# A change to a kernel

A Trainium2 kernel in Tile. Each change is traced through the code before it is run; then its result is given, and at the end why.

## The inputs

From the reference program:

~~~python
kernel_name = 'mk_sandwich_d1_jaxref_r4_7a4c79'
_drawn_inputs = setup_inputs
def setup_inputs(seed: int=0):
    np.random.seed(seed)
    _w = jnp.asarray
    def _L0_attn_setup():
        import jax, jax.numpy as jnp
        import numpy as np
        B, N, D = (8, 256, 256)
        H = 16
        HD = D // H
        key = jax.random.key(seed)
        ks = jax.random.split(key, 5)
        s = 0.02
        return {'x': jax.random.normal(ks[0], (B, N, D), dtype=jnp.float32), 'w_attn': jax.random.normal(ks[1], (D, 3 * D), dtype=jnp.float32) * s, 'b_attn': jnp.zeros((3 * D,), dtype=jnp.float32), 'w_proj': jax.random.normal(ks[2], (D, D), dtype=jnp.float32) * s, 'b_proj': jnp.zeros((D,), dtype=jnp.float32)}
    _L0_attn_in = _L0_attn_setup()
    def _L0_ffn_setup():
        import jax, jax.numpy as jnp
        import numpy as np
        D_IN, D_HID = (256, 1024)
        def _ternary(key, shape):
            return jax.random.randint(key, shape, -1, 2).astype(jnp.float32)
        def _tlin(x, w, s):
            return jnp.einsum('bsi,oi->bso', x, w) * s
        key = jax.random.key(seed)
        ks = jax.random.split(key, 12)
        inv = lambda fan: 1.0 / np.sqrt(fan).astype(np.float32)
        return {'x': jax.random.normal(ks[0], (4, 512, D_IN), dtype=jnp.float32), 'w1_w': _ternary(ks[1], (D_HID, D_IN)), 'w1_s': jax.random.uniform(ks[2], (D_HID,), dtype=jnp.float32) * inv(D_IN), 'w2_w': _ternary(ks[3], (D_HID, D_IN)), 'w2_s': jax.random.uniform(ks[4], (D_HID,), dtype=jnp.float32) * inv(D_IN), 'h1_w': _ternary(ks[5], (D_HID, D_HID)), 'h1_s': jax.random.uniform(ks[6], (D_HID,), dtype=jnp.float32) * inv(D_HID), 'h2_w': _ternary(ks[7], (D_HID, D_HID)), 'h2_s': jax.random.uniform(ks[8], (D_HID,), dtype=jnp.float32) * inv(D_HID), 'w3_w': _ternary(ks[9], (D_IN, D_HID)), 'w3_s': jax.random.uniform(ks[10], (D_IN,), dtype=jnp.float32) * inv(D_HID)}
    _L0_ffn_in = _L0_ffn_setup()
    _d = {'L0_attn_x': _L0_attn_in['x'], 'L0_attn_w_attn': _L0_attn_in['w_attn'], 'L0_attn_b_attn': _L0_attn_in['b_attn'], 'L0_attn_w_proj': _L0_attn_in['w_proj'], 'L0_attn_b_proj': _L0_attn_in['b_proj'], 'L0_ffn_w1_w': _L0_ffn_in['w1_w'], 'L0_ffn_w1_s': _L0_ffn_in['w1_s'], 'L0_ffn_w2_w': _L0_ffn_in['w2_w'], 'L0_ffn_w2_s': _L0_ffn_in['w2_s'], 'L0_ffn_h1_w': _L0_ffn_in['h1_w'], 'L0_ffn_h1_s': _L0_ffn_in['h1_s'], 'L0_ffn_h2_w': _L0_ffn_in['h2_w'], 'L0_ffn_h2_s': _L0_ffn_in['h2_s'], 'L0_ffn_w3_w': _L0_ffn_in['w3_w'], 'L0_ffn_w3_s': _L0_ffn_in['w3_s']}
    _x0 = _d['L0_attn_x']
    _d['L0_attn_x'] = jax.random.normal(jax.random.fold_in(jax.random.key(seed), 1), (1, 4096, 256), dtype=_x0.dtype)
    del _x0
    return _d
def setup_inputs(seed=0):
    import zlib
    import numpy as np
    out = dict(_drawn_inputs(seed))
    spreads = {'L0_attn_b_attn': (0.0, 0.1), 'L0_attn_b_proj': (0.0, 0.1)}
    factors = {}
    for name, (base, spread) in spreads.items():
        noise = np.random.default_rng([zlib.crc32(name.encode()), seed]).standard_normal(out[name].shape)
        drawn = base * np.exp(spread * noise) if base else spread * noise
        out[name] = jnp.asarray(drawn.astype(out[name].dtype))
    for name, factor in factors.items():
        out[name] = (out[name] * factor).astype(out[name].dtype)
    return out
~~~

## The kernel

This version passes the check below. Parts that the changes do not touch are left out, as marked.

~~~python
from collections import deque
from contextlib import ExitStack
from itertools import chain, cycle
import concourse.bass as bass
import concourse.tile as tile
from concourse import mybir
from concourse._compat import with_exitstack
from concourse.masks import make_identity
F32 = mybir.dt.float32
F32R = mybir.dt.float32r
AF = mybir.ActivationFunctionType
ALU = mybir.AluOpType
AX = mybir.AxisListType
PSUM = bass.MemoryType.PSUM
P = 128
QB = 512
NT = QB // P
# ... lines 18 to 23 stand in the diff
class Background:
    BESIDE, PE, ACT, HEAD = "beside", "pe", "act", "head"
# ... lines 26 to 31 stand in the diff
            self.beside()
            done = next(gen, False)
        return done
    def add(self, name, gen, size, products=0):
        self.work.append([name, gen, size, True, products])
    def run(self, job):
        job[2] = max(job[2] - 1, 0)
        job[4] -= job[3] == self.PE
        job[3] = self.piece(job[1])
        if job[3] is False:
            self.work.remove(job)
        return job[3] is not False
    def step(self):
        while self.work:
            if self.run(self.work[0]):
                return
    def pace(self, left):
        for _ in range(-(-sum(size for _, _, size, *_ in self.work) // left)):
            self.step()
    def beat(self, slack, places):
        crowded = sum(job[4] for job in self.work) > places
        acts = min(slack + 1, 3) if slack else int(crowded)
        clear = True
        for job in list(self.work):
            if job[3] == self.ACT:
                while acts and job[3] == self.ACT:
                    acts -= 1
                    self.run(job)
            elif job[3] == self.PE:
# ... lines 61 to 66 stand in the diff
    def finish(self, name=None):
        while self.work and (name is None or any(w[0] == name for w in self.work)):
            self.step()
@with_exitstack
def sandwich_kernel(
    ctx: ExitStack,
# ... lines 73 to 89 left out
):
    nc = tc.nc
    S, D = x.shape
    F = w1.shape[1]
    H = 16
    HD = D // H
    HW = 32
    VW = HD + 1
    G = H // 4
    NB = S // QB
    DC = D // P
    FC = F // P
    SCALE = HD ** -0.5
    const = ctx.enter_context(tc.tile_pool(name="const", bufs=1))
    lent = []
    xpool = ctx.enter_context(tc.tile_pool(name="xpool", bufs=3))
    scratch = ctx.enter_context(
        tc.tile_pool(name="scratch", bufs=1, space=bass.MemoryType.DRAM)
    )
    stat = ctx.enter_context(tc.tile_pool(name="stat", bufs=3))
    def rows(src, j):
        return src[j * QB : (j + 1) * QB, :].rearrange("(t p) d -> p t d", p=P)
# ... lines 112 to 114 left out
        return t
    x1 = [
        scratch.tile([QB, D], F32, tag=f"x1_{j}", name=f"x1_{j}") for j in range(NB)
# ... lines 118 to 130 stand in the diff
        for key, src in sources.items()
    }
    ident = const.tile([P, P], F32, tag="ident", name="ident")
    make_identity(nc, ident)
    nc.vector.tensor_reduce(
        other, ident.rearrange("p (h e) -> p e h", e=HW)[:, HD, :], AX.X, ALU.add
    )
    nc.vector.tensor_scalar(other, other, -1.0, 1.0, ALU.mult, ALU.add)
    neghalf = const.tile([P, NT], F32, tag="neghalf", name="neghalf")
# ... lines 140 to 177 left out
    pieces = ctx.enter_context(tc.tile_pool(name="pieces", bufs=1))
    def piece(tag, name, dtype=F32):
        return pieces.tile([P, QB], dtype, tag=tag, name=name)
# ... lines 181 to 186 left out
    for key, at in (("h1", 0), ("h2", FC)):
# ... lines 188 to 197 left out
    PREP, PROJECT, NORM = 26, 28, 12
    def project(j, room):
        last = j == NB - 1
# ... lines 201 to 203 left out
        heads = weighed[j].rearrange("g (h e) n -> (g h) e n", e=HW)
        nc.sync.dma_start(out=sums, in_=heads[:, HD, :].rearrange("h (a n) -> h a n", a=8))
        for _ in range(5 if 1 < j < NB - 1 else 3):
# ... lines 207 to 219 left out
        for _ in range(4):
# ... lines 221 to 228 left out
        for half in range(0, NT, 2):
# ... lines 230 to 259 left out
        if not last:
            for t in range(NT):
# ... lines 262 to 264 left out
                yield Background.ACT if t < NT - 1 else True
        rstd = (layernorm_rstd if last else rstd_of)(mv)
        for t in range(NT):
            (normalize if last else shift_and_scale)(
                y[:, t, :], y[:, t, :], mv, rstd, t, nc.gpsimd
            )
            nc.gpsimd.tensor_tensor(y[:, t, :], y[:, t, :], xj[:, t, :], ALU.add)
# ... lines 272 to 291 stand in the diff
            for _ in range(3):
                yield True
        else:
            xb[j] = early
        xj = xb[j]
        mv = stat.tile([P, NT, 2], F32, tag="mv", name=f"mvf_{j}")
        for t in range(NT):
            layernorm_stats(xj[:, t, :], mv, t)
            yield True
        rstd = layernorm_rstd(mv)
        xh = room.tokens(j)
        for t in range(NT):
            normalize(xh[:, t, :], xj[:, t, :], mv, rstd, t)
# ... lines 305 to 311 stand in the diff
                    pts[c][:, t * P : (t + 1) * P], xh[:, t, c * P : (c + 1) * P], ident
                )
        done(pts)
        yield True
    ALL_ENGINES = {
        mybir.EngineType.PE,
# ... lines 318 to 330 left out
    def attention(shared):
        xT0, W = [], {}
        if not shared:
            xb.clear()
            xb.update({j: load_block(j) for j in range(2)})
        with ExitStack() as actx:
            aw = actx.enter_context(tc.tile_pool(name="aw", bufs=1))
            kv = actx.enter_context(tc.tile_pool(name="kv", bufs=1))
            wk2 = actx.enter_context(tc.tile_pool(name="wk2", bufs=2))
# ... lines 340 to 357 stand in the diff
                    return [wk1.tile([P, DC, QB], F32, tag=t, name=f"{t}o_{j}") for t in ("o", "T")]
                def tokens(self, j):
                    return wk1.tile([P, NT, D], F32, tag="y", name=f"y_{j}")
            wqk = [piece(f"wqk{d}", f"wqk{d}") for d in range(DC)]
            for d in range(DC):
# ... lines 363 to 395 left out
                )
                return ones, identr, mask
            ones, identr, mask = (None,) * 3 if shared else constants()
# ... lines 399 to 405 stand in the diff
                for j in range(NB)
# ... lines 407 to 413 stand in the diff
                        ps,
                        lhsT=wqk[d][:, i * D + c * P : i * D + (c + 1) * P],
                        rhs=xTs[j][:, d, :],
                        start=(d == 0),
                        stop=(d == DC - 1),
# ... lines 419 to 447 left out
            def queries(j, g):
                qT[j, g] = [
                    load_rows(f"q{pr}", f"q{pr}_{j}_{g}", "q", j, 4 * g + 2 * pr) for pr in range(2)
                ]
            chunks = [(n, c) for n in range(G * NB) for c in range(n // G + 1)]
            RING = 2 * NB
            kT, asked = {}, [0]
            def keys(n, c):
                for pr in range(2):
                    kT[n, c, pr] = load_rows(
                        f"k{asked[0] % RING}_{pr}", f"k{n}_{c}_{pr}", "k", c, 4 * (n % G) + 2 * pr
# ... lines 459 to 465 stand in the diff
                        return
                    keys(*chunks[asked[0]])
                    if n >= 2 * G:
                        return
            xTs = {}
            def prep(j, engine=nc.gpsimd):
# ... lines 472 to 476 left out
                ahead = j < 2
# ... lines 478 to 506 left out
                lent.append(True)
                nc.scalar.copy(xT, ps)
                yield Background.PE
                for s in "kq":
                    for c in range(DC):
# ... lines 512 to 518 stand in the diff
                            nc.tensor.matmul(
                                ps[:, t, :],
                                lhsT=xT[:, c, (half + t) * P : (half + t + 1) * P],
                                rhs=wv[:, c, :],
                                start=(c == 0),
                                stop=(c == DC - 1),
                            )
                    lent.append(True)
                    nc.scalar.copy(
                        v_heads[:, half : half + 2, :, 0:HD],
                        ps.rearrange("p t (h d) -> p t h d", d=HD),
# ... lines 530 to 542 stand in the diff
                    mx = stat.tile([P, 4, NB], F32, tag="mx", name=f"mx_{j}_{g}_{t}")
                    for c in range(j + 1):
# ... lines 545 to 551 stand in the diff
                    self.diagonal = c == j
                def products(self):
                    j, g, t, c, pr = self.at
                    n = self.n
                    for i, ps in enumerate(self.ps.values()):
                        r = slice(i * P // 2, (i + 1) * P // 2)
                        nc.tensor.matmul(
                            ps[:, 0:n],
                            lhsT=qT[j, g][pr][r, t * P : (t + 1) * P],
                            rhs=kT[G * j + g, c, pr][r, 0:n],
                            start=True,
                            stop=True,
                        )
                def finish(self, hold=False):
                    j, g, t, c, pr = self.at
                    n = self.n
                    heads = list(self.ps.items())
                    if hold:
                        h, ps = heads.pop(0)
                        held = const.tile(
                            [P, QB], F32, tag=f"xT0{'hl'[c % 2]}", name=f"held_{j}_{g}_{t}_{c}"
# ... lines 573 to 580 stand in the diff
                                held[:, 0:n],
                                held[:, 0:n],
                                -3.0e38,
# ... lines 584 to 586 left out
                                accum_out=self.mx[:, h, c : c + 1],
# ... lines 588 to 606 left out
                    neg, mcol = self.neg, self.mcol
# ... lines 608 to 612 left out
                    high = stat.tile([P, NT, 4], F32R, tag="high", name=f"high_{j}_{g}")
                    nc.vector.tensor_copy(high, neg)
                    col = mcol.rearrange("p t (i pr e) -> p t pr i e", i=2, pr=2)
                    by_pair = [a.rearrange("p t (pr i) -> p t pr i", pr=2) for a in (neg, high)]
# ... lines 617 to 653 stand in the diff
                        nc.tensor.matmul(
                            ps[:, t * P : (t + 1) * P],
                            lhsT=self.mcol[:, t, :],
# ... lines 657 to 664 left out
            class ScoreUnit:
                def __init__(self, j, g, kt, pr, alone=False):
                    self.at = j, g, kt, pr
                    c, tt = divmod(kt, NT)
                    self.k = kT[G * j + g, c, pr][:, tt * P : (tt + 1) * P]
                    self.diagonal = c == j
                    self.q0 = tt * P if self.diagonal else 0
                    name = f"s_{j}_{g}_{kt}_{pr}"
                    if alone:
                        self.ps = [bank(f"{name}_{i}") for i in range(2)]
                    else:
                        both = ps_s.tile([P, 2, QB], F32, tag="s", name=name)
                        self.ps = [both[:, i, :] for i in range(2)]
                    self.sources = [p[:, None, :] for p in self.ps] if alone else [both]
                def products(self):
                    j, g, kt, pr = self.at
                    for m in range(1 if shared else 2):
                        for i in range(2):
                            r = slice(i * P // 2, (i + 1) * P // 2)
                            nc.tensor.matmul(
                                self.ps[i][:, self.q0 :],
                                lhsT=ones[pr][r, :] if m else self.k[r, :],
                                rhs=(mT[j, g] if m else qT[j, g][pr])[r, self.q0 :],
# ... lines 688 to 693 stand in the diff
                    e = ep.tile([P, 2, QB], F32, tag="e", name=f"e_{j}_{g}_{kt}_{pr}")
                    at = 0
                    for ps in self.sources:
                        n = ps.shape[1]
                        nc.scalar.activation(
# ... lines 699 to 705 stand in the diff
                        at = e[:, :, q0 : q0 + P]
                        nc.gpsimd.affine_select(
                            out=at,
                            in_=at,
                            compare_op=ALU.is_ge,
                            fill=0.0,
                            base=0,
                            pattern=[[0, 2], [1, P]],
                            channel_multiplier=-1,
                        )
                    return e
# ... lines 717 to 723 stand in the diff
                    if not self.queue or self.queue[0][0] > now:
# ... lines 725 to 730 stand in the diff
                        o = (4 * g + h) * VW
                        nc.tensor.matmul(
# ... lines 733 to 760 stand in the diff
            def halve_weights():
                places = [
                    (key, (slice(c * P, (c + 1) * P), slice(o, o + PW)))
                    for key, src in sources.items()
                    for c in range(src.shape[0] // P)
                    for o in range(0, src.shape[1], PW)
# ... lines 767 to 777 left out
                for n, (key, at) in enumerate(places):
# ... lines 779 to 783 left out
                    hi = wk2.tile([P, PW], F32R, tag="wh", name="wh")
                    nc.gpsimd.tensor_copy(hi, w)
                    nc.gpsimd.tensor_tensor(w, w, hi, ALU.subtract)
                    nc.gpsimd.tensor_scalar(w, w, 0.0, None, ALU.is_equal)
                    nc.gpsimd.tensor_tensor(fit, fit, w, ALU.mult)
# ... lines 789 to 803 stand in the diff
            def first_features(pts):
                xT0.extend(
                    const.tile([P, DC, QB], F32R, tag=f"xT0{p}", name=f"xT0{p}") for p in "hl"
                )
                for c in range(DC):
                    hi, lo = (t[:, c, :] for t in xT0)
                    nc.scalar.copy(hi, pts[c])
                    nc.vector.tensor_tensor(lo, pts[c], hi, ALU.subtract)
            items = [(j, g) for j in range(NB) for g in range(G)]
            count = [NT * (j + 1) for j, g in items]
            first = [sum(count[:n]) for n in range(len(items) + 1)]
            stream = (pair for item in items for pair in maxima(*item))
            rows_due = deque()
            def issue(unit, **how):
# ... lines 818 to 824 stand in the diff
                    rows_due.popleft()[1].to_rows()
            ahead, begun_pair, item = [], [], (0, 0)
            def unit_beside():
                j, g = item
                if not begun_pair and 1 <= j < NB - 1 and g < G - 1 and len(ahead) < NT:
                    begun_pair.extend(next(stream))
                    ahead.append(1)
                if begun_pair:
                    issue(MaxUnit(*begun_pair.pop(0)))
            values = Values()
            alone = cycle((False, False, True))
            issued = now = 0
# ... lines 837 to 845 left out
            nc.vector.tensor_tensor(bp, bp, ps, ALU.add)
            for j in range(2):
                work = prep(j, (nc.vector, nc.gpsimd)[j])
                while bg.piece(work) is not False:
                    pass
                if j == 0:
# ... lines 852 to 929 stand in the diff
            f1 = fctx.enter_context(tc.tile_pool(name="f1", bufs=1))
            f2 = fctx.enter_context(tc.tile_pool(name="f2", bufs=2))
            hp = fctx.enter_context(tc.tile_pool(name="hp", bufs=2 if halves else 3))
            ps_f = fctx.enter_context(tc.tile_pool(name="ps_f", bufs=6, space=PSUM))
            ps_t = fctx.enter_context(tc.tile_pool(name="ps_t", bufs=2, space=PSUM))
            fctx.enter_context(tc.manual_schedule(engines=ALL_ENGINES))
            def single(ap):
                return ap.bitcast(F32R) if halves else ap
# ... lines 938 to 943 stand in the diff
                    return [
                        t for i in range(parts, 3) for t in activations(DC, f"oi{i}_{parts}")
                    ]
# ... lines 947 to 952 left out
            room, bg = Room(), Background()
# ... lines 954 to 1031 left out
                    in_=y[:, ts, :],
                )
            for j in range(NB):
                xT = xTs[j]
# ... lines 1036 to 1043 stand in the diff
                    za, = linear("w1", [oc], xT, DC, f"za{parts}_{j}")
                    zb, = linear("w2", [oc], xT, DC, f"zb{parts}_{j}")
                    sl = f2.tile([P, QB], F32, tag="sl", name=f"sl{parts}_{j}_{oc}")
                    nc.scalar.activation(sl, za, AF.Silu, scale=s1[:, oc : oc + 1])
# ... lines 1048 to 1053 left out
                if j + 1 < NB:
                    norm = norm_block(j + 1, room, keep_features(j + 1), early)
# ... lines 1056 to 1091 left out
                for t, ps in chain(outputs(range(2), 2), *(outputs([t]) for t in range(2, NT))):
                    nc.vector.tensor_tensor(y[:, t, :], ps[:, 0:D], s3, ALU.mult)
                    layernorm_stats(y[:, t, :], mv, t)
                    if j == NB - 1:
                        one = slice(t, t + 1)
                        due.append((j, y, mv, one, layernorm_rstd(mv[:, one, :])))
                        while len(due) > (t < NT - 1):
                            leave(*due.pop(0))
# ... lines 1100 to 1111 stand in the diff
    import numpy as np
    import concourse.bacc as bacc
    from concourse.bass_utils import run_bass_kernel_spmd
# ... lines 1115 to 1129 left out
    args = [
        nc.dram_tensor(k, v.shape, mybir.dt.from_np(v.dtype), kind="ExternalInput").ap()
# ... lines 1132 to 1138 left out
~~~

## The check

Each version is built for the chip and then run in the instruction-level simulator with its race detector on. The run must end, and the outputs must be finite and agree with the reference within bounds. A version can fail by a data race, a semaphore race, a deadlock, NaN or inf, wrong values, a read of memory that it has not written, or a refusal by the build. The simulator fills memory that was never written with NaN and refuses most reads of bytes that still belong to an earlier tile. Tile gives a tile its slot at its first write; tiles of one tag take their slots in the order in which the code first writes them, while other ready work may be reordered; a deadlock over slots is found when the kernel is built. The race detector takes semaphore waits and drains, with what follows from them, as order. Queue order serves between TensorE's matmuls and transposes, except in the row-tile case below; on another engine it does not order a compute instruction's write after an earlier compute instruction's read, whatever the distance. It also counts as data races, when nothing orders them, two engines on one PSUM bank and 32-partition quadrant, reads included; two matmuls from different row tiles of one tiling mode into one bank and quadrant; and two Pool instructions in which different Q7 cores both read or both write the same 16 partitions, the cores being counted from each operand's start partition. A wait on an engine's compute instruction covers its earlier compute instructions. Most reads of SBUF or PSUM bytes last written under another tensor's name are refused, padding included.

## Change 1, to the kernel above

~~~diff
--- before.py
+++ after.py
@@ -18,6 +18,7 @@
 NEG = -1.0e30
 EPS = 1e-5
 LEAST = 2.0**-12
+RISE = 24.0
 LAG = 2
 EARLY = 2
 LEAD = 3
@@ -26,6 +27,7 @@
     def __init__(self, beside=lambda: None):
         self.work = deque()
         self.beside = beside
+        self.at = 0
     def piece(self, gen):
         done = next(gen, False)
         while done == self.BESIDE:
@@ -61,6 +63,21 @@
                 if clear and (slack or crowded):
                     self.run(job)
                     slack = crowded = 0
+            elif clear or job[3] != self.HEAD:
+                self.run(job)
+            clear = clear and not job[4]
+    def even(self, every):
+        self.at = (self.at + 1) % every
+        pe, act, clear = not self.at, True, True
+        for job in list(self.work):
+            if job[3] == self.ACT:
+                if act:
+                    act = False
+                    self.run(job)
+            elif job[3] == self.PE:
+                if clear and pe:
+                    pe = False
+                    self.run(job)
             elif clear or job[3] != self.HEAD:
                 self.run(job)
             clear = clear and not job[4]
@@ -118,13 +135,11 @@
     ]
     xb = {j: load_block(j) for j in range(2)}
     flag = ctx.enter_context(tc.tile_pool(name="flag", bufs=1)).tile(
-        [1, 1], mybir.dt.int32, tag="flag", name="flag"
+        [1, 2], mybir.dt.int32, tag="flag", name="flag"
     )
-    least, other, close = (ctx.enter_context(tc.tile_pool(name=n, bufs=1)).tile([P, m], F32, tag=n, name=n) for n, m in (("least", G * NB), ("other", 1), ("close", 1)))
-    distant = ctx.enter_context(tc.tile_pool(name="distant", bufs=1)).tile(
-        [1, 1], mybir.dt.int32, tag="distant", name="distant"
-    )
-    lows = scratch.tile([1, P], F32, tag="lows", name="lows")
+    checks = ctx.enter_context(tc.tile_pool(name="checks", bufs=1))
+    least = checks.tile([P, G * NB], F32, tag="least", name="least")
+    other = checks.tile([P, 1], F32, tag="other", name="other")
     sources = {"w1": w1, "w2": w2, "h1": h1, "h2": h2, "w3": w3}
     rounded = {
         key: scratch.tile(list(src.shape), F32, tag=f"r_{key}", name=f"r_{key}")
@@ -272,20 +287,6 @@
             yield True
         nc.sync.dma_start(out=rows(x1[j], 0), in_=y)
         yield True
-    def tell_distant():
-        nc.vector.tensor_reduce(close, least, AX.X, ALU.min)
-        nc.vector.tensor_scalar(close, close, LEAST, None, ALU.is_ge)
-        nc.vector.tensor_tensor(close, close, other, ALU.max)
-        yield True
-        nc.sync.dma_start(out=lows.rearrange("o p -> p o"), in_=close)
-        row = const.tile([1, P], F32, tag="row", name="row")
-        nc.sync.dma_start(out=row, in_=lows)
-        for _ in range(4):
-            yield True
-        total = stat.tile([1, 1], F32, tag="total", name="total")
-        nc.vector.tensor_reduce(total, row, AX.X, ALU.add)
-        nc.vector.tensor_scalar(distant, total, float(P), None, ALU.is_lt)
-        yield True
     def norm_block(j, room, done, early=None):
         if early is None:
             xb[j] = load_block(0, x1[j])
@@ -305,7 +306,7 @@
         yield True
         if early is not None:
             yield True
-        pts = [room.bank(f"ptf_{j}_{c}") for c in range(DC)]
+        pts = room.banks(f"ptf_{j}")
         for c in range(DC):
             for t in range(NT):
                 nc.tensor.transpose(
@@ -340,18 +341,27 @@
             wk1 = actx.enter_context(tc.tile_pool(name="wk1", bufs=1))
             qp = actx.enter_context(tc.tile_pool(name="qp", bufs=3))
             if shared:
-                top = actx.enter_context(tc.tile_pool(name="top", bufs=3))
+                top = actx.enter_context(tc.tile_pool(name="top", bufs=2))
             ep = actx.enter_context(tc.tile_pool(name="ep", bufs=5))
-            ps_s = actx.enter_context(tc.tile_pool(name="ps_s", bufs=2, space=PSUM))
+            ps_s = actx.enter_context(
+                tc.tile_pool(name="ps_s", bufs=3 if shared else 2, space=PSUM)
+            )
             ps_av = actx.enter_context(tc.tile_pool(name="ps_av", bufs=1, space=PSUM))
-            ps_m = actx.enter_context(tc.tile_pool(name="ps_m", bufs=3, space=PSUM))
+            ps_m = actx.enter_context(
+                tc.tile_pool(name="ps_m", bufs=1 if shared else 3, space=PSUM)
+            )
             def bank(name):
                 return ps_m.tile([P, 512], F32, tag="m", name=name)
             def two_banks(name):
                 return ps_s.tile([P, 2, QB], F32, tag="s", name=name)
             class Room:
                 def bank(self, name):
-                    return two_banks(name)[:, 0, :]
+                    return bank(name) if shared else two_banks(name)[:, 0, :]
+                def banks(self, name):
+                    if shared:
+                        both = two_banks(name)
+                        return [both[:, c, :] for c in range(DC)]
+                    return [self.bank(f"{name}_{c}") for c in range(DC)]
                 def block(self, j):
                     return xpool.tile([P, NT, D], F32, tag="x", name=f"x{j}")
                 def features(self, j):
@@ -399,7 +409,6 @@
             nc.scalar.dma_start(out=wp, in_=w_proj.rearrange("(c p) f -> p c f", p=P))
             nc.scalar.dma_start(out=bp, in_=b_proj.partition_broadcast(P))
             vb, qT, mT, shifts = [], {}, {}, {}
-            lead, WAIT = (4, 6) if shared else (LEAD, 4)
             halves_of = {
                 (s, j): scratch.tile([H, 2, 2, HD, QB], F32, tag=f"{s}_{j}", name=f"{s}_{j}")
                 for s in "kq"
@@ -407,7 +416,7 @@
             }
             def features(j, s, c, engine):
                 i = "qk".index(s)
-                ps = two_banks(f"p{s}_{j}_{c}")[:, 0, :]
+                ps = room.bank(f"p{s}_{j}_{c}")
                 for d in range(DC):
                     yield Background.BESIDE
                     nc.tensor.matmul(
@@ -459,7 +468,7 @@
                     )
                 asked[0] += 1
             def ask(n, kt):
-                while asked[0] < len(chunks) and chunks[asked[0]][0] <= n + 2:
+                while asked[0] < len(chunks) and chunks[asked[0]][0] <= n + (1 if shared else 2):
                     if asked[0] >= RING and chunks[asked[0] - RING] >= (n, (kt - 1) // NT):
                         return
                     if n >= 2 * G and kt % 2:
@@ -512,7 +521,7 @@
                         yield from features(j, s, c, engine)
                         yield Background.PE
                 for half in range(0, NT, 2):
-                    ps = two_banks(f"pv_{j}_{half}")[:, 0, :].rearrange("p (t f) -> p t f", t=2)
+                    ps = room.bank(f"pv_{j}_{half}").rearrange("p (t f) -> p t f", t=2)
                     for t in range(2):
                         yield Background.BESIDE
                         for c in range(DC):
@@ -530,13 +539,6 @@
                     )
                     yield Background.PE if half < NT - 2 else True
             def maxima(j, g):
-                if shared:
-                    mx = top.tile([P, 4 * NT * NB], F32, tag="mx_all", name=f"mx_{j}_{g}")
-                    for t in range(NT):
-                        for c in range(j + 1):
-                            n = QB if c < j else (t + 1) * P
-                            yield [(j, g, t, c, pr, n, mx) for pr in (1, 0)]
-                    return
                 mcol = mcols[g % 2]
                 neg = stat.tile([P, NT, 4], F32, tag="neg", name=f"neg_{j}_{g}")
                 for t in range(NT):
@@ -545,7 +547,7 @@
                         n = QB if c < j else (t + 1) * P
                         yield [(j, g, t, c, pr, n, mx, neg, mcol) for pr in (1, 0)]
             class MaxUnit:
-                def __init__(self, j, g, t, c, pr, n, mx, neg=None, mcol=None):
+                def __init__(self, j, g, t, c, pr, n, mx, neg, mcol):
                     self.at = j, g, t, c, pr
                     self.n, self.mx, self.neg, self.mcol = n, mx, neg, mcol
                     self.ps = {h: bank(f"pm_{j}_{g}_{t}_{c}_{h}") for h in (2 * pr, 2 * pr + 1)}
@@ -573,8 +575,6 @@
                         )
                         nc.scalar.copy(held[:, 0:n], ps[:, 0:n])
                         heads.append((h, held))
-                    if shared:
-                        return self.overall(heads, held if hold else None)
                     for h, ps in heads:
                         if not self.diagonal and hold and ps is held:
                             nc.vector.tensor_scalar(
@@ -617,37 +617,7 @@
                     nc.vector.tensor_copy(col[:, :, :, :, 0], by_pair[1])
                     nc.vector.tensor_tensor(col[:, :, :, :, 1], *by_pair, ALU.subtract)
                     return True
-                def overall(self, heads, held):
-                    j, g, t, c, pr = self.at
-                    mx, n = self.mx, self.n
-                    for h, ps in heads:
-                        at = 4 * (t * (j + 1) + c) + h
-                        if ps is held:
-                            nc.vector.tensor_scalar(
-                                ps[:, 0:n],
-                                ps[:, 0:n],
-                                -3.0e38,
-                                None,
-                                ALU.max,
-                                ALU.max,
-                                accum_out=mx[:, at : at + 1],
-                            )
-                        else:
-                            nc.vector.tensor_reduce(mx[:, at : at + 1], ps[:, 0:n], AX.X, ALU.max)
-                    if not (pr == 0 and self.diagonal and t == NT - 1):
-                        return False
-                    col = stat.tile([P, 1], F32, tag="col", name=f"col_{j}_{g}")
-                    nc.vector.tensor_reduce(col, mx[:, 0 : 4 * NT * (j + 1)], AX.X, ALU.max)
-                    nc.sync.dma_start(out=highest[j * G + g, :, None], in_=col)
-                    self.all = top.tile([P, P], F32, tag="all", name=f"all_{j}_{g}")
-                    nc.sync.dma_start(out=self.all, in_=highest[j * G + g].partition_broadcast(P))
-                    return True
                 def to_rows(self):
-                    if shared:
-                        j, g = self.at[:2]
-                        shift = shifts[j, g] = stat.tile([P, 1], F32, tag="shift", name=f"shift_{j}_{g}")
-                        nc.vector.tensor_reduce(shift, self.all, AX.X, ALU.max, negate=True)
-                        return
                     j, g = self.at[:2]
                     ps = two_banks(f"pmt_{j}_{g}")[:, 0, :]
                     for t in range(NT):
@@ -688,6 +658,14 @@
                                 start=(m == 0),
                                 stop=(shared or m == 1),
                             )
+                def maximum(self):
+                    both, out = self.sources[0], next(columns)
+                    if self.q0:
+                        nc.vector.tensor_reduce(out, both[:, :, self.q0 :], AX.XY, ALU.max)
+                    else:
+                        nc.vector.tensor_reduce(
+                            out, both.rearrange("p a n -> p (a n)"), AX.X, ALU.max
+                        )
                 def finish(self):
                     j, g, kt, pr = self.at
                     q0 = self.q0
@@ -699,7 +677,7 @@
                             e[:, at : at + n, q0:],
                             ps[:, :, q0:],
                             AF.Exp,
-                            **({"bias": shifts[j, g]} if shared else {}),
+                            **({"bias": shifts[j]} if shared else {}),
                         )
                         at += n
                     if self.diagonal:
@@ -717,7 +695,7 @@
             class Values:
                 def __init__(self):
                     self.queue = deque()
-                    self.av = None
+                    self.av = self.part = self.again = None
                 def add(self, j, g, kt, q0, es, now):
                     self.queue.append((now + LAG, j, g, kt, q0, es))
                 def step(self, now):
@@ -725,6 +703,7 @@
                         return
                     _, j, g, kt, q0, es = self.queue.popleft()
                     last = NT * (j + 1) - 1
+                    settled = shared and (j, g) == items[-1] and kt == NT * j - 1
                     if self.av is None:
                         self.av = ps_av.tile([P, QB], F32, tag="av", name=f"av_{j}_{g}")
                     for h in range(4):
@@ -733,28 +712,44 @@
                             self.av[h * HW : (h + 1) * HW, q0:],
                             lhsT=vb[kt // NT][:, kt % NT, o : o + HW],
                             rhs=es[h // 2][:, h % 2, q0:],
-                            start=(kt == 0),
-                            stop=(kt == last),
+                            start=(kt == 0 or kt == self.again),
+                            stop=(kt == last or settled),
                         )
+                    if settled:
+                        self.part = wk1.tile([P, QB], F32, tag="av_sb", name=f"part_{j}_{g}")
+                        nc.vector.tensor_copy(self.part, self.av)
+                        self.av, self.again = bank(f"av_{j}_{g}_rest"), kt + 1
+                        nc.vector.tensor_reduce(least[:, -1:], self.part, AX.X, ALU.min)
+                        nc.vector.tensor_reduce(close, least, AX.X, ALU.min)
+                        nc.vector.tensor_scalar(close, close, LEAST, None, ALU.is_ge)
+                        nc.vector.tensor_tensor(close, close, other, ALU.max)
                     if kt == last:
-                        av_sb = wk1.tile([P, QB], F32, tag="av_sb", name=f"av_sb_{j}_{g}")
-                        lent.append(True)
-                        nc.scalar.copy(av_sb, self.av)
+                        if self.part is None:
+                            av_sb = wk1.tile([P, QB], F32, tag="av_sb", name=f"av_sb_{j}_{g}")
+                            lent.append(True)
+                            nc.scalar.copy(av_sb, self.av)
+                        else:
+                            av_sb = self.part
+                            nc.vector.tensor_tensor(av_sb, av_sb, self.av, ALU.add)
                         self.av = None
                         nc.sync.dma_start(out=weighed[j][g], in_=av_sb)
-                        if shared:
+                        if shared and (j, g) != items[-1]:
                             at = j * G + g
                             nc.vector.tensor_reduce(
                                 least[:, at : at + 1], av_sb, AX.X, ALU.min
                             )
                         if g == G - 1 and j < NB - 1:
                             bg.add(("project", j), project(j, room), PROJECT, 2)
-            if shared:
-                highest = scratch.tile([G * NB, P], F32, tag="highest", name="highest")
-            else:
+            if not shared:
                 mcols = [aw.tile([P, NT, P], F32R, tag=f"mcol{i}", name=f"mcol{i}") for i in range(2)]
                 for mcol in mcols:
                     nc.gpsimd.memset(mcol.bitcast(F32), 0.0)
+            if shared:
+                run, within, close = (
+                    aw.tile([P, n], F32, tag=tag, name=tag)
+                    for n, tag in ((2, "run"), (NB, "within"), (1, "close"))
+                )
+                nc.gpsimd.memset(run, -3.0e38)
             PW = 256
             fit = aw.tile([P, PW], F32, tag="fit", name="fit")
             nc.gpsimd.memset(fit, 1.0)
@@ -789,15 +784,32 @@
                     done.append((key, at, hi))
                     yield True
                 store()
-            def count_low():
-                col = stat.tile([P, 1], F32, tag="col", name="col")
-                nc.vector.tensor_reduce(col, fit, AX.X, ALU.add)
-                ps = two_banks("pcol")[:, 0, :]
-                nc.tensor.transpose(ps[0:1, 0:P], col, ident)
-                total = stat.tile([1, 1], F32, tag="total", name="total")
-                nc.vector.tensor_reduce(total, ps[0:1, 0:P], AX.X, ALU.add)
-                nc.vector.tensor_scalar(flag, total, float(P * PW), None, ALU.is_lt)
-            bg = Background(lambda: unit_beside())
+            def rise_of(at, cols, name):
+                rise = stat.tile([P, cols.shape[1]], F32, tag="rise", name=name)
+                nc.vector.tensor_scalar(
+                    rise, cols, shifts[at], RISE, ALU.add, ALU.is_le
+                )
+                nc.vector.tensor_reduce(within[:, at : at + 1], rise, AX.X, ALU.min)
+            def next_shift(j):
+                nc.vector.tensor_reduce(run[:, 1:2], mxs[j][:, 0 : 6 * NT * (j + 1)], AX.X, ALU.max)
+                nc.vector.tensor_reduce(run[:, 0:1], run, AX.X, ALU.max)
+                spread(run[:, 0:1], j + 1)
+            def spread(col, j):
+                ps = bank(f"pshift_{j}")[:, 0:P]
+                nc.tensor.matmul(
+                    ps, lhsT=col.to_broadcast([P, P]), rhs=ident, start=True, stop=True
+                )
+                shifts[j] = aw.tile([P, 1], F32, tag=f"shift{j}", name=f"shift{j}")
+                nc.vector.tensor_reduce(shifts[j], ps, AX.X, ALU.max, negate=True)
+            def count_unfit():
+                good = stat.tile([P, 2], F32, tag="good", name="good")
+                nc.vector.tensor_reduce(good[:, 0:1], fit, AX.X, ALU.min)
+                nc.vector.tensor_reduce(good[:, 1:2], within, AX.X, ALU.min)
+                nc.vector.tensor_tensor(good[:, 1:2], good[:, 1:2], close, ALU.mult)
+                ps = bank("pgood")[0:1, 0:2]
+                nc.tensor.matmul(ps, lhsT=neghalf[:, 0:1], rhs=good, start=True, stop=True)
+                nc.vector.tensor_scalar(flag, ps, -0.5 * P, None, ALU.is_gt)
+            bg = Background((lambda: None) if shared else (lambda: unit_beside()))
             halving = halve_weights()
             actx.enter_context(tc.manual_schedule(engines=ALL_ENGINES))
             room = Room()
@@ -818,7 +830,7 @@
                 unit.products()
                 done = unit.finish(**how)
                 if done is True:
-                    rows_due.append((now + WAIT, unit))
+                    rows_due.append((now + 4, unit))
                 return done
             def rows_of(limit):
                 while rows_due and rows_due[0][0] <= limit:
@@ -852,78 +864,113 @@
                     for n in range(2):
                         queries(*items[n])
                         keys(*chunks[n])
-            while issued < first[1] + lead:
-                for args in next(stream):
-                    issue(MaxUnit(*args))
-                issued += 1
-            rows_of(now + WAIT)
-            for n, (j, g) in enumerate(items):
-                if n + 2 < len(items):
-                    queries(*items[n + 2])
-                if g == G - 1 and j < EARLY:
-                    bg.finish(("prep", j + 2))
-                if g == 1 and j > EARLY:
+            mxs = {}
+            for n, (j, g) in enumerate(items) if shared else ():
+                if n + 1 < len(items) and items[n + 1] not in qT:
+                    queries(*items[n + 1])
+                if g == 0:
+                    mxs[j] = top.tile([P, 2 * G * NT * (j + 1)], F32, tag="mx", name=f"mx_{j}")
+                    columns = iter(mxs[j][:, i : i + 1] for i in range(2 * G * NT * (j + 1)))
+                if g == 2 and j + 1 < NB:
                     bg.finish(("prep", j + 1))
-                if shared and (j, g) == (NB - 2, 1):
+                if (j, g) == (NB - 2, 1):
                     for key in ("w1", "w2"):
                         W[key] = weight_pieces(key, TAGS[key])
                         load_pieces(rounded[key], W[key])
                 if (j, g) == (NB - 1, G - 2):
-                    for _ in halving if shared else ():
+                    for _ in halving:
                         pass
                     bg.add(("norm", 0), norm_block(0, room, first_features), NORM)
-                if shared and (j, g) == (NB - 1, G - 1):
+                if (j, g) == (NB - 1, G - 1):
                     W["h1"] = weight_pieces("h1", TAGS["h1"])
                     load_pieces(rounded["h1"], W["h1"])
-                item = j, g
-                if g == G - 1:
-                    issued += len(ahead)
-                    ahead.clear()
-                begun = issued
-                goal = min(first[min(n + 2, len(items))] + lead, first[-1])
                 for kt in range(count[n]):
                     ask(n, kt)
-                    if (g, kt) == (0, 2) and j + 2 < NB:
-                        bg.add(("prep", j + 2), prep(j + 2), PREP, 7)
-                    due = begun + (goal - begun) * (kt + 1) // count[n] - issued
-                    if shared and goal == first[-1]:
-                        due = min(begun + kt + 1, goal) - issued
-                    pairs = [next(stream) for _ in range(due)]
-                    issued += due
-                    es = []
-                    if pairs:
-                        unit = MaxUnit(*pairs[0][0])
-                        issue(unit, hold=not (lent or xT0) and unit.n > QB // 2 and kt <= NT * j)
-                        lent.clear()
-                    es = [
-                        issue(ScoreUnit(j, g, kt, pr, not pairs and next(alone)))
-                        for pr in range(2)
-                    ]
-                    if pairs:
-                        issue(MaxUnit(*pairs[0][1]))
+                    if (g, kt) == (0, 2) and 0 < j < NB - 1:
+                        bg.add(("prep", j + 1), prep(j + 1), PREP, 7)
+                    if (g, kt) == (0, 3) and j:
+                        rise_of(j - 1, mxs[j - 1], f"rise_{j}")
+                    units = [ScoreUnit(j, g, kt, pr) for pr in range(2)]
+                    for unit in units:
+                        unit.products()
+                        unit.maximum()
+                        if n or kt:
+                            es = [*es[-1:], unit.finish()]
+                    if not n and not kt:
+                        nc.vector.tensor_reduce(run[:, 0:1], mxs[0][:, 0:2], AX.X, ALU.max)
+                        spread(run[:, 0:1], 0)
+                        es = [unit.finish() for unit in units]
                     values.step(now + 1)
-                    for pair in pairs[1:]:
-                        for args in pair:
-                            issue(MaxUnit(*args))
                     now += 2
                     values.add(j, g, kt, max(kt - NT * j, 0) * P, es, now - 1)
-                    rows_of(now)
-                    if j < EARLY:
-                        bg.pace(count[n] - kt + count[n] * max(G - 2 - g, 0))
-                    else:
-                        past = max(kt - NT * j, 0)
-                        bg.beat(past, (NT - 1) * (G + 1 - g) - past)
-                    if shared and j > 0 and kt % 4 == 2 and kt < NT * j:
+                    bg.even(j + 1)
+                    if j > 0 and kt % 4 == 2 and kt < NT * j:
                         next(halving, None)
-                rows_of(now + 2)
-                if shared and n == len(items) - 2:
-                    count_low()
+                if g == G - 2 and j + 1 < NB:
+                    next_shift(j)
+            if shared:
+                rise_of(NB - 1, mxs[NB - 1], "rise_last")
+                values.step(now)
+                now += 1
+                count_unfit()
+            if not shared:
+                while issued < first[1] + LEAD:
+                    for args in next(stream):
+                        issue(MaxUnit(*args))
+                    issued += 1
+                rows_of(now + 4)
+                for n, (j, g) in enumerate(items):
+                    if n + 2 < len(items):
+                        queries(*items[n + 2])
+                    if g == G - 1 and j < EARLY:
+                        bg.finish(("prep", j + 2))
+                    if g == 1 and j > EARLY:
+                        bg.finish(("prep", j + 1))
+                    if (j, g) == (NB - 1, G - 2):
+                        bg.add(("norm", 0), norm_block(0, room, first_features), NORM)
+                    item = j, g
+                    if g == G - 1:
+                        issued += len(ahead)
+                        ahead.clear()
+                    begun = issued
+                    goal = min(first[min(n + 2, len(items))] + LEAD, first[-1])
+                    for kt in range(count[n]):
+                        ask(n, kt)
+                        if (g, kt) == (0, 2) and j + 2 < NB:
+                            bg.add(("prep", j + 2), prep(j + 2), PREP, 7)
+                        due = begun + (goal - begun) * (kt + 1) // count[n] - issued
+                        pairs = [next(stream) for _ in range(due)]
+                        issued += due
+                        if pairs:
+                            unit = MaxUnit(*pairs[0][0])
+                            hold = not (lent or xT0) and unit.n > QB // 2 and kt <= NT * j
+                            issue(unit, hold=hold)
+                            lent.clear()
+                        es = [
+                            issue(ScoreUnit(j, g, kt, pr, not pairs and next(alone)))
+                            for pr in range(2)
+                        ]
+                        if pairs:
+                            issue(MaxUnit(*pairs[0][1]))
+                        values.step(now + 1)
+                        for pair in pairs[1:]:
+                            for args in pair:
+                                issue(MaxUnit(*args))
+                        now += 2
+                        values.add(j, g, kt, max(kt - NT * j, 0) * P, es, now - 1)
+                        rows_of(now)
+                        if j < EARLY:
+                            bg.pace(count[n] - kt + count[n] * max(G - 2 - g, 0))
+                        else:
+                            past = max(kt - NT * j, 0)
+                            bg.beat(past, (NT - 1) * (G + 1 - g) - past)
+                    rows_of(now + 2)
             while values.queue:
                 values.step(now)
                 now += 1
             bg.finish()
         return xT0, W
-    def feed_forward(halves, xT0, W, tell=False):
+    def feed_forward(halves, xT0, W):
         parts = 2 if halves else 1
         with ExitStack() as fctx:
             fw = fctx.enter_context(tc.tile_pool(name="fw", bufs=1))
@@ -938,6 +985,8 @@
             class Room:
                 def bank(self, name):
                     return ps_t.tile([P, QB], F32, tag="t", name=f"{name}_{parts}")
+                def banks(self, name):
+                    return [self.bank(f"{name}_{c}") for c in range(DC)]
                 def block(self, j):
                     return f1.tile([P, NT, D], F32, tag="yf", name=f"x{j}_{parts}")
                 def features(self, j):
@@ -1036,8 +1085,6 @@
                 ha = activations(FC, f"ha{parts}_{j}")
                 if j + 1 < NB:
                     early = load_block(0, x1[j + 1])
-                if j == 0 and tell:
-                    bg.add("distant", tell_distant(), 8)
                 if j == 1:
                     bg.add("project", project(NB - 1, room), PROJECT)
                 for oc in range(FC):
@@ -1100,12 +1147,11 @@
                 if j < NB - 1:
                     leave(j, y, mv, slice(0, NT), layernorm_rstd(mv))
     ahead = attention(True)
-    low = nc.values_load(flag, min_val=0, max_val=1)
+    low, far = (nc.values_load(flag[:, i : i + 1], min_val=0, max_val=1) for i in range(2))
     with tc.If(low < 1) as either:
-        feed_forward(True, *ahead, True)
+        feed_forward(True, *ahead)
     with either.Else():
-        feed_forward(False, *ahead, True)
-    far = nc.values_load(distant, min_val=0, max_val=1)
+        feed_forward(False, *ahead)
     with tc.If(far > 0):
         feed_forward(False, *attention(False))
 def kernel(**inputs):
~~~

### Trace

1. The diff, hunk by hunk.
- `RISE = 24.0`, `Background.at`, and `even(every)`: a new pacing method that runs a PE piece only when `self.at` wraps.
- `flag` grows to `[1, 2]`. `close`, `distant` and `lows` go, and `least` and `other` share pool `checks`.
- `tell_distant` is removed. `norm_block` calls `room.banks`.
- Attention pools: shared mode has `top` bufs 2, `ps_s` bufs 3, `ps_m` bufs 1. `Room.bank` uses tag "m" when shared.
- `features` and the value products use `room.bank`. `ask` looks one item ahead when shared.
- The shared maxima path is removed. `ScoreUnit.maximum` writes columns of `mxs[j]`, and the Exp bias is `shifts[j]`.
- `Values` gains `part`, `again` and `settled`, and a second accumulator `bank(f"av_{j}_{g}_rest")`.
- New tiles `run`, `within`, `close`. New functions `rise_of`, `next_shift`, `spread`, `count_unfit`.
- The main loop is split into shared and unshared versions. The final branches read `flag[:, 0:1]` and `flag[:, 1:2]`.

2. PSUM totals. A `ps_s` tile `[P, 2, QB]` F32 is 4096 bytes, two banks. Shared: 3*2 + 1 + 1 = 8 banks. Unshared: 2*2 + 1 + 3 = 8. The Trainium skill's PSUM page gives 8 banks, so both fit. In shared mode tag "m" has exactly one slot.

3. Do the column counts agree? G = 4, NT = 4, so `mxs[j]` has 2*4*4*(j+1) = 32(j+1) columns. Units per j: 4 groups * 4(j+1) kt * 2 = 32(j+1). For j=0 that is 32, for j=7 it is 256. `next_shift(j)` runs after g=2 and reads `6 * NT * (j + 1)` = 24(j+1) columns, exactly three groups' worth. All are written, so this closes.

4. Who writes `shifts[0]` before the first Exp? At n=0, kt=0 both units run products and `maximum`, `run[:, 0:1]` is reduced from `mxs[0][:, 0:2]`, `spread` writes `shifts[0]`, and only then do the units finish. The product in `spread` gives out[m, n] = sum over k of col[k]*ident[k, n] = col[n], and the reduce with `negate=True` gives minus the maximum. `run` was set to -3.0e38, so `next_shift` reads written bytes. Shifts 1 to 7 come from `next_shift(0)` to `next_shift(6)`. Closed.

5. `es = [*es[-1:], unit.finish()]`: with es = [a0, a1] the first unit gives [a1, b0] and the second [b0, b1]. At n=0, kt=0 the branch is skipped and es is set afterwards. The values use trails by one trip, so four `e` tiles are live against `bufs=5`. Closed.

6. Are all columns of `within` and `least` written? `rise_of(j - 1)` runs for j=1..7 and `rise_of(NB - 1)` after the loop: columns 0 to 7. `least` columns 0 to 30 come from the `kt == last` branch, and column 31 from `least[:, -1:]` under `settled`. The `close` reduction follows it. Closed.

7. The flag. `neghalf` as lhsT `[P, 1]` and `good` `[P, 2]` give `[1, 2]`. The name implies -0.5, though the line that fills it is left out. All good gives -64, and `is_gt` -64 gives 0; any bad partition gives 1. The writer is VectorE, reading one PSUM operand. Legal.

8. The new accumulator. `settled` holds for (7, 3), kt = 27. Then `self.av, self.again = bank(f"av_{j}_{g}_rest"), kt + 1`. At kt=28 q0 is 0 and `start` is true over all 512 columns, so later accumulations at q0 = 128, 256, 384 land on started columns. The first sum is copied to `part` before the accumulator is left. The values are sound. But this tile takes the only slot of tag "m" from kt=28's matmul until `nc.vector.tensor_tensor(av_sb, av_sb, self.av, ALU.add)` at kt=31. Does anything else ask for tag "m" in that span?

9. Candidates within the loop. `norm_block` uses `room.banks`, which in shared mode is `two_banks` from `ps_s`. `next_shift` needs `j + 1 < NB`, so it does not run for j=7. Halving is exhausted at (7, 2). `project(6)` was added at the start of j=7; its 28 nominal pieces have 128 trips, and only its PE pieces wait for a trip in eight, so it should be finished. The loop itself closes on these lines, apart from project's unprinted ones.

10. After the loop: `values.step(now)`, `now += 1`, `count_unfit()`, and the last takes `bank("pgood")`, tag "m". Has kt=31 been consumed by then? Run the counter, with `now` = N at the top of the kt=31 trip.
- The kt=30 entry was added after `now` became N with argument N-1, so its due time is N-1+LAG = N+1.
- `values.step(now + 1)` is step(N+1), which pops kt=30.
- `now += 2` gives N+2. `values.add(..., now - 1)` appends due time N+1+2 = N+3.
- After the loop `values.step(now)` is step(N+2). The test `self.queue[0][0] > now` is N+3 > N+2, true, so it returns. Nothing is popped.
- `now` becomes N+3, then `count_unfit()` is issued.
- Only afterwards does `while values.queue: values.step(now)` run step(N+3) and pop kt=31.

11. Is there an older backlog that could change the count? The first trip finds an empty queue, and every later trip pops one and adds one, so exactly one entry remains after each trip. Item boundaries do not touch `now`. The call after the loop is therefore a no-op, with kt=31 outstanding.

12. The resulting order on TensorE is: kt=30 into `av_7_3_rest`; the `pgood` matmul; kt=31 into `av_7_3_rest`. The first write of `pgood` needs the single "m" slot. That slot is freed after every access to `av_7_3_rest`, the kt=31 matmuls and the vector add included. Those matmuls stand behind `pgood` on TensorE. `actx.enter_context(tc.manual_schedule(engines=ALL_ENGINES))` is active here and `ALL_ENGINES` begins with PE, so the written order appears to be the issue order. The slot wait then closes on itself: `pgood` waits for `av_7_3_rest`, whose last matmul waits behind `pgood`.

13. Could the scheduler lift kt=31 ahead? If ready work could pass under `manual_schedule`, the matmuls on `es` of kt=31 would be free to go and the cycle would vanish. The name and the explicit engine list speak against it. The vector queue has the same shape: the `flag` comparison reads `pgood` and precedes the closing add that would release the slot.

14. Remaining places. `queries` for item n+1 at g=3 needs prep(j+1), forced by `bg.finish` at g=2; closed. Key ring of 16: at j=7, eight current chunks plus eight next chunks fit. `part` keeps tag `av_sb` from kt=27 to kt=31 with no other user; closed. The unshared path keeps three "m" slots and never sets `settled`.

15. Weighing. Numbers, shapes and PSUM totals hold. The one fault is the single "m" slot held by `av_7_3_rest` when `pgood` is requested, one step before the last values product. It depends on Python counting, which is certain, and on written order being kept. The forecast is a slot deadlock found when the kernel is built.

Verdict before the run: it deadlocks (chance of passing: 20 in 100).

### Result

The version deadlocked.

~~~text
DeadlockException: Deadlock detected!
Tile w1_0_0_8513 (needed by I-8517, InstDMACopy from kernel.py::206) is waiting for a slot of tag 'wqk0' of pool 'pieces' (bufs=1); all of that tag's slots are held by wqk0_160.
Tile s_6_1_15_1_8888 (needed by I-8894, InstMatmult from kernel.py::654) is waiting for a slot of tag 's' of pool 'ps_s' (bufs=3); all of that tag's slots are held by s_6_1_14_0_8863, s_6_1_14_1_8864, s_6_1_15_0_8887.
If the tiles on a line above must be live at the same time, raise bufs= for their tag or give some of them another tag.
  line 1181, in kernel: with tile.TileContext(nc) as tc:
~~~

## Trying a fix

The message stops at `w1_0_0`, waiting for `wqk0`, the one slot held by `wqk0_160`. `weight_pieces("w1", ...)` runs at (NB - 2, 1) = (6, 1). The last user of `wqk` there is `prep(7)`, whose `features` products read it. The removed loop forced that prep with `g == 1 and j > EARLY` just above the load; the change forces it only at `g == 2`. So the load waits for products written after it. The wait of `s_6_1_15_1` behind three `s` tiles likely follows through work queued behind that load. The load must follow the forced finish: moving it to (6, 2) does that and keeps the new pacing. Steps 10 to 12 hold too: `pgood` asks for the single "m" slot while `av_7_3_rest` still awaits kt=31. It should come from `ps_s`.

~~~diff
--- before.py
+++ after.py
@@ -807,5 +807,5 @@
                 nc.vector.tensor_reduce(good[:, 1:2], within, AX.X, ALU.min)
                 nc.vector.tensor_tensor(good[:, 1:2], good[:, 1:2], close, ALU.mult)
-                ps = bank("pgood")[0:1, 0:2]
+                ps = two_banks("pgood")[:, 0, :][0:1, 0:2]
                 nc.tensor.matmul(ps, lhsT=neghalf[:, 0:1], rhs=good, start=True, stop=True)
                 nc.vector.tensor_scalar(flag, ps, -0.5 * P, None, ALU.is_gt)
@@ -874,5 +874,5 @@
                 if g == 2 and j + 1 < NB:
                     bg.finish(("prep", j + 1))
-                if (j, g) == (NB - 2, 1):
+                if (j, g) == (NB - 2, 2):
                     for key in ("w1", "w2"):
                         W[key] = weight_pieces(key, TAGS[key])
~~~

At (6, 2) `bg.finish(("prep", 7))` now stands above the load, so every product on `wqk` is written first. `pgood` takes a `ps_s` slot whose score tiles are all finished before it, and PSUM stays at eight banks. The remaining risk lies in left-out lines: a tag of `TAGS` with another late user, a bank that `project` holds over a yield, or a fault past (6, 1) that the build had not reached. Passing is more likely than not. Chance of passing: 77 in 100.

The patched version passed the check.

The run confirms that the build's deadlock is gone and the check passes; the patched version was not run on a chip. It does not separate the two hunks, so the move of `pgood` to `ps_s` is not proven necessary. The patch cures the fault for the check and keeps the later `bg.finish`. It issues the `w1` and `w2` loads one item later. The part on the `s` tiles, marked likely, and the risks in the forecast rest on left-out lines.

## Why change 1 failed

A slot passes on only after the last access to its holder. When that access is written behind the waiting load, and other work queued behind the load holds it up, neither can go on. The message names the slot and its holder, and its second line shows TensorE stopped at a score tile of (6, 1) as well. The path from the load to that tile is inferred, as it runs through left-out lines. Before the change, `bg.finish(("prep", j + 1))` ran at `g == 1`, just above the weight load, so the load always came after the last such access. The change put the forced finish at `g == 2` and left the load at (6, 1).

On a chip. The build stops while the instructions are being ordered, so no program exists and nothing reaches a chip.

The trace in hindsight. The forecast of a deadlock was right, but the trace reached it by another cause. Steps 10 to 12 decided it, while the build stopped far earlier, at item (6, 1).

Step 15, "The one fault is the single "m" slot", is false: the fault reported is a slot of pool `pieces`. Step 14 tested the moved `bg.finish` only for `queries`, not for the weight load, and step 1 did not list that move.

The count in steps 10 and 11 holds on the printed lines, but no run tested the `pgood` cycle alone. The patched version does not have it, since `two_banks("pgood")` takes tag `s`. Step 13 inferred from a name that `manual_schedule` keeps the written order; the result supports that without proving it for this pair. Step 9 left `project` open, as its lines are left out.

To carry over. When a change moves the point that forces background work to finish, list each tile that this work still reads or writes, and check that no tile of the same tag needs its slot before the new point.
